# A change to a kernel

A Trainium2 kernel in raw Bass. Each change is traced through the code before it is run; then its result is given, and at the end why.

## The inputs

From the reference program:

~~~python
kernel_name = 'mk_xattn_ffn_d1_seqx_r4_8ee709'
~~~

The reference program's inputs, by name, type and shape:

~~~text
x: float32 [1, 2048, 256]
ctx_1024: float32 [1, 1601, 256]
mask_BxS2_ik0: int32 [1, 1601]
L0_xattn_Wq: float32 [256, 256]
L0_xattn_Wk: float32 [256, 256]
L0_xattn_Wv: float32 [256, 256]
L0_xattn_Wo: float32 [256, 256]
L0_xattn_Wg: float32 [256, 256]
L0_xattn_bg: float32 [256]
L0_ffn_gate_w: float32 [256, 8]
L0_ffn_w1: float32 [8, 256, 128]
L0_ffn_w2: float32 [8, 128, 256]
L0_ffn_w3: float32 [8, 256, 128]
~~~

## The kernel

This version passes the check below. Parts that the changes do not touch are left out, as marked.

~~~python
from contextlib import ExitStack
import numpy as np
import concourse.bass as bass
from concourse import mybir
F32 = mybir.dt.float32
BF16 = mybir.dt.bfloat16
F32R = mybir.dt.float32r
I32 = mybir.dt.int32
ALU = mybir.AluOpType
ACT = mybir.ActivationFunctionType
AX_X = mybir.AxisListType.X
P = 128
TOK, KEYS, D, H, DK = 2048, 1601, 256, 16, 16
E, HID = 8, 128
CH = 512
NC = TOK // CH
TPC = CH // P
NT = TOK // P
KT = (KEYS + P - 1) // P
KD = D // P
KP = 1602
G = H // 4
O_BANK = 7
ORDER = (1, 2, 3, 0)
POS = {c: p for p, c in enumerate(ORDER)}
NSLOT = 2
MASKED = -(2.0 ** 99)
FLOOR = -1.0e20
TINY = 1.0e-30
PASS = 1 / 2.4
READ_ACT, READ_DVE, SIGNAL, DRAIN = 50, 65, 30, 170
RELOAD, SWITCH, HOP, LOAD, PIECE = 107, 110, 2500, 9000, 3000
SPREAD = 0.6
AHEAD = 1000
TOLERANCE = 100
MOST = {"st": 3, "mx": 5}
PATIENCE = {"turn": 1000, "route": 3000, "project": 6000, "weights": 0, "feed": 4000}
EPS = 1e-5
VW = DK + 1
Y_BANKS = (5, 6)
Q_PARTS = (0, 0, 1)
K_PARTS = (0, 1, 0)
HALF = P // 2
HP = H // 2
GP = 2
ROW_MASK = len(Q_PARTS) * DK
ROW_MAX = ROW_MASK + 1
ROWS = ROW_MAX + 2
KEYS_OF = ((0, 1), (2,), (3,), ())
FIRST_M = (1, 0, 0, 0)
FIRST_TILE = (0, 8, 12, KT, KT)
ARRIVE = {"x": 5500, "wk": 6800, "wq": 8000, "wv": 12000, "wg": 18000, "ctx": (6800, 8500, 20000, 22000)}
def key_tiles(c):
    return min(TPC * (c + 1), KT)
def key_rows(j):
    return min(P, KEYS - P * j)
def chunk_keys(c):
    return min(CH, KEYS - CH * c)
def unit_width(n, j):
    return CH - max(0, P * (j - TPC * ORDER[n // G]))
def max_pieces(n):
# ... lines 62 to 73 left out
    return out
def early(e):
    return POS[e[3]] == 0 if e[1] == "q" else e[3] in KEYS_OF[0]
def fast(e):
    return early(e) and e[2] == 0
def on_dve(e):
    return e[0] == "norm" and e[1] == 0 and POS[e[2]] == 0
def projections(p):
# ... lines 82 to 86 left out
    if p == 0:
        select = {(w, k): [("sel", w, k, pair) for pair in range(4)] for w, k in (("k", 0), ("k", 1), ("q", c))}
        return [*norm, ("kq", "k", 0, 0), ("kq", "k", 0, 1), *select["k", 0], *turn, *select["k", 1], ("kq", "q", 0, c),
                ("kq", "k", 1, 0), *select["q", c], ("kq", "k", 1, 1), ("kload", p), ("kq", "q", 1, c), ("qload", p), *values, *gate]
# ... lines 91 to 93 left out
    half = len(values) // 2
    return [*steps, *values[:half], *turn, ("kq", "q", 0, c), ("kq", "q", 1, c), ("qload", p), *values[half:], *gate, ("sigmoid", c)]
def router(c):
    return [("gT", c, 0), ("gT", c, 1), ("wo", c, 0), ("wo", c, 1), ("bn", 1, c), ("stat", 1, c),
            ("norm", 1, c), ("xT1", c, 0), ("xT1", c, 1), ("logits", c), ("rexp", c), ("rank0", c), ("rank1", c),
            ("rank", c), ("sT", c)]
# ... lines 100 to 115 left out
def finish(c):
    return [(kind, c, part) for part in range(2) for kind in ("yT", "out")]
def consumer(e):
    kind = e[0]
    if kind == "kq":
        return "dve" if early(e) else "act"
    if kind == "sel":
        return ("act", "dve")[e[3] % 2]
    if kind in ("v", "xT0", "st", "mT", "sT"):
        return "act"
    if kind in ("gT", "xT1"):
        return "act" if POS[e[1]] < NC - 1 else "dve"
    return "dve" if kind in ("gate", "mx", "oT", "wo", "logits", "a", "b", "yT") else None
def pe_time(e):
    kind = e[0]
    if kind == "kq":
        return 8 * PASS * (chunk_keys(e[3]) if e[1] == "k" else CH)
    if kind == "st":
        return PASS * unit_width(e[2], e[3]) + 25
    if kind == "mx":
        return PASS * max_pieces(e[1])[e[2]][3] + 25
    if kind == "pv":
        return 4 * PASS * unit_width(e[2], e[3]) + 60
    return {"sel": 460, "v": 860, "gate": 1720, "wo": 1720, "xT0": 450, "xT1": 450, "gT": 450, "oT": 450, "sT": 450, "mT": 230,
            "logits": 900, "a": 1380, "b": 1380, "y": 1400, "yT": 500}.get(kind, 0)
def read_time(e):
    kind, per = e[0], (1 / 1.2, READ_ACT) if consumer(e) == "act" else (1 / 0.96, READ_DVE)
    if kind == "kq":
        return (2 if consumer(e) == "act" else 1) * (per[0] * (chunk_keys(e[3]) if e[1] == "k" else CH) + per[1])
    if kind == "st":
        return per[0] * unit_width(e[2], e[3]) + per[1]
    if kind == "mx":
        return per[0] * max_pieces(e[1])[e[2]][3] + per[1]
    if kind in ("v", "logits"):
        return per[0] * D + per[1]
    return per[0] * CH + per[1] + (450 if kind == "oT" else 90 if kind in ("a", "b", "wo", "gate", "yT") else 0)
ALONE = {"bn": ("dve", 750), "stat": ("dve", 1350), "mred": ("dve", 170),
# ... lines 153 to 155 left out
THEN = {"stat": 1050, "mred": 1100, "mT": 2300, "xs": 2300, "ws": 2700, "h": 1200, "hl": 1200, "gm": 750, "norm": 2100}
def make_plan():
# ... lines 158 to 182 left out
    due, before = {}, 0.0
# ... lines 184 to 193 left out
    def all_st(n):
        return [("st", last_unit[n], n, key_tiles(ORDER[n // G]) - 1, h) for h in range(4)]
    def needs(e):
# ... lines 197 to 201 left out
        if kind == "kq":
            return [("xT0", e[3], 1)] if e[1] == "q" else []
        if kind == "sel":
            return [("kq", e[1], 0, e[2])]
        if kind == "xT0":
# ... lines 207 to 217 left out
        if kind == "mx":
            p, g = e[1] // G, e[1] % G
            old = [("mred", e[1] - 2)] if e[1] >= 2 else []
            if p == 0 and g < 2:
                return [("sel", w, c, pair) for w, c in (("k", 0), ("k", 1), ("q", ORDER[0])) for pair in range(4)] + old
            return ([("kload", p)] if KEYS_OF[p] else []) + [("qload", p)] + old
        if kind == "mred":
# ... lines 225 to 279 left out
    def arrival(e):
        kind = e[0]
        if kind == "bn" and not e[1]:
            return ARRIVE["x"] if POS[e[2]] == 0 else 20000
        if kind == "kq":
            return ARRIVE["ctx"][e[3]] if e[1] == "k" else ARRIVE["wq"]
        return {"v": ARRIVE["wv"], "gate": ARRIVE["wg"]}.get(kind, 0)
# ... lines 287 to 313 left out
    def banks(e):
        return range(5) if feeding else range(7)
    def serve(engine, at, cost):
        free[engine] = max(free[engine], at) + cost
        return free[engine]
    def on_pool(e, at):
        begin = max(free["pool"], at)
        others["pool"].append((begin, len(plan), e))
        return serve("pool", at, THEN[e[0]])
    def on_sp(e, at):
        others["sp"].append((at, len(plan), e))
# ... lines 325 to 344 left out
    def put(e, at):
# ... lines 346 to 366 left out
        engine = consumer(e)
        if engine:
# ... lines 369 to 371 left out
            if kind == "kq":
# ... lines 373 to 375 left out
                at = serve("act", max(at, stage_free[ring]), 480) + 60
                if early(e):
                    at = serve("dve", at, 600)
                    over = at
# ... lines 380 to 393 left out
            done[e] = bank_free[b]
            if kind == "sel":
                stage_free[kq_index[(e[1], 0, e[2])]] = end
            elif kind == "mT":
# ... lines 398 to 403 left out
    def deadline(name, e, at):
        if name == "maxima" and e[1] >= G * (NC - 1):
            return first_at[e] + 5000
        if name in ("scores", "maxima") and consumer(e) and e[0] != "mT":
            return free[consumer(e)] - pe_time(e) - DRAIN - (AHEAD if name == "scores" else 0)
        if name == "values" and e[0] == "pv":
            more = sum(len(g) for g in streams["scores"] if g[0][1] <= e[1] + 1) if "scores" in streams else 0
            return free["act"] + more * 476 - pe_time(e) - 400
        if name == "project" and loads_made < 4:
            return first_at[e] + 500
        return first_at[e] + PATIENCE.get(name, 0)
# ... lines 415 to 443 left out
def half(e):
    return (e[4] if e[0] == "st" else max_pieces(e[1])[e[2]][1]) % 2 if e[0] in ("st", "mx") else 0
def build(nc, x, ctx_t, mask, wq_t, wk_t, wv_t, wo_t, wg_t, bg, gate_w, w1, w2, w3, out):
    plan, units, places, others = make_plan()
    item_at = {}
    for engine in ("act", "dve"):
# ... lines 450 to 457 left out
    first_st = next(e for e in plan if e[0] == "st")
    last_sel = [e for e in plan if e[0] == "sel"][-1]
    first_sel = next(e for e in plan if e[0] == "sel")
    last_mx = {e[1]: e for e in plan if e[0] == "mx"}
    early = [e for e in plan if e[0] in ("kq", "v", "xT0", "gate", "sel")]
    early_of = {engine: [e for e in early if consumer(e) == engine][-1] for engine in ("act", "dve")}
    sel_of = {engine: [e for e in plan if e[0] == "sel" and consumer(e) == engine][-1] for engine in ("act", "dve")}
    feed_at = {e[1:]: i for i, e in enumerate([e for e in plan if e[0] == "y"])}
    keys_done = G * (NC - 1) - 1
    with ExitStack() as ctx:
        def sb(name, shape, dt, stack=ctx):
            return stack.enter_context(nc.sbuf_tensor(name, shape, dt))
        def sem(name):
            return ctx.enter_context(nc.semaphore(name))
        def scratch(name, shape, dt):
            return nc.dram_tensor(name, shape, dt, kind="Internal").ap()
# ... lines 474 to 479 left out
        x_lo = sb("x_lo", [P, NC, TPC * D], F32R)
        qaug = sb("qaug", [P, 2, HP, CH], F32R)
        vaug = sb("vaug", [P, KT * H * VW + 16], F32)
        kaug0 = sb("kaug0", [P, HP, CH], F32R)
        probs = sb("probs", [P, NSLOT, 4, CH], F32)
        with ExitStack() as attention:
            kaug1 = sb("kaug1", [P, HP, KP - CH], F32R, attention)
        w_hi = sb("w_hi", [P, E, 3, D], F32R)
        x_hi = sb("x_hi", [P, 2, KD, CH], F32R)
        u_even = sb("u_even", [P, CH], F32)
        sb("spare", [P, HP * (KP - CH) - E * 3 * D - 2 * KD * CH - CH], F32)
        o_sb = sb("o_sb", [P, CH], F32)
        att_sb = sb("att_sb", [P, TPC, D], F32)
        att_t = sb("att_t", [P, KD, CH], F32)
        xn_sb = sb("xn_sb", [P, TPC, D], F32)
        wo_sb = sb("wo_sb", [P, KD, D], F32)
        gw_sb = sb("gw_sb", [P, KD, E], F32)
        ident = sb("ident", [P, P], F32)
        eye_b = sb("eye_b", [P, 3, P], BF16)
        tri_b = sb("tri_b", [P, 3, P], BF16)
        lower = sb("lower", [P, E, E], F32)
        pmax = sb("pmax", [P, 2, TPC, 4, 4], F32)
        rmax = sb("rmax", [P, 2, TPC * 4], F32)
        nmax = sb("nmax", [P, 2, TPC * 4], F32)
        nmax_b = sb("nmax_b", [P, 2, TPC, 2, 2, GP], BF16)
        m_row = sb("m_row", [8, CH], F32R)
        stat6 = sb("stat6", [P, TPC, 6], F32)
        stat2 = sb("stat2", [P, TPC, 2], F32)
        var_e = sb("var_e", [P, TPC], F32)
        rstd = sb("rstd", [P, TPC], F32)
        minus_half = sb("minus_half", [P, TPC], F32)
        rsum = sb("rsum", [P, TPC, 4], F32)
        rinv = sb("rinv", [P, TPC, 4], F32)
        r_max = sb("r_max", [P, TPC], F32)
        r_log = sb("r_log", [P, TPC, E], F32)
        r_exp = sb("r_exp", [P, TPC, E], F32)
        r_sum = sb("r_sum", [P, TPC], F32)
        r_inv = sb("r_inv", [P, TPC], F32)
        r_prob = sb("r_prob", [P, TPC, E], F32)
        r_gt, r_eq = (att_t[:, a, 0:TPC * E * E].rearrange("p (t i j) -> p t i j", t=TPC, i=E) for a in (0, 1))
        r_rank = sb("r_rank", [P, TPC, E], F32)
        scale_sb = sb("scale_sb", [P, TPC, E], F32)
        sT_sb = sb("sT_sb", [E, CH], F32)
        with ExitStack() as early:
            ctx_sb = sb("ctx_sb", [P, KD, KEYS], F32, early)
            wq_sb = sb("wq_sb", [P, KD, D], F32, early)
            wk_sb = sb("wk_sb", [P, KD, D], F32, early)
            wv_sb = sb("wv_sb", [P, KD, D], F32, early)
            wg_sb = sb("wg_sb", [P, KD, D], F32, early)
            xn_t = sb("xn_t", [P, KD, CH], F32, early)
            bg_sb = sb("bg_sb", [P, D], F32, early)
            stage = [sb(f"stage{s}", [P, 2, CH], F32R, early) for s in range(2)]
            rest = sb("rest", [P, CH], F32, early)
            sel = sb("sel", [P, 4, P], F32R, early)
            mark = sb("mark", [P, 2, P], F32R, early)
            spot = sb("spot", [P, 32], F32, early)
        with ExitStack() as raw:
            w_sb = sb("w_sb", [P, E, 3, D], F32, raw)
        w_lo = sb("w_lo", [P, E, 3, D], F32R)
        u_sb = (u_even, sb("u_odd", [P, CH], F32))
        v_sb = sb("v_sb", [P, 2, CH], F32)
        h_hi = sb("h_hi", [P, 2, CH], F32R)
        h_lo = sb("h_lo", [P, 2, CH], F32R)
        words = probs[:, :, :, :].rearrange("p s h q -> p (s h q)")
        y_sb = words[:, 0:4 * CH].rearrange("p (s a q) -> p s a q", s=2, a=KD)
        idle_rows = qaug[:, 1, :, :].rearrange("p h q -> p (h q)")
        aug_rows = idle_rows[0:ROWS - ROW_MASK, 0:KP]
        ones_all = idle_rows[:, KP:KP + CH]
        ones_row = ones_all[0:1, :]
        mask_i = words[:, 0:KEYS].bitcast(I32)
        scale_bc = qaug[:, 0, :, :].bitcast(F32)
        vflat = vaug[:, 0:KT * H * VW].rearrange("p (t h w) -> p t h w", t=KT, h=H)
        ident_b = eye_b[:, 1, :]
        psum = {i: ctx.enter_context(nc.psum_tensor(f"bank{i}", [P, CH], F32)) for i in range(8)}
        def bank_of(e):
            return psum[places[e][0]]
        def keys_at(b, rows, hp, k0, w):
            side = kaug0[b:b + rows, hp, k0:k0 + w] if k0 < CH else kaug1[b:b + rows, hp, k0 - CH:k0 - CH + w]
            return side
        def made(e):
            return (act_full if consumer(e) == "act" else dve_full), item_at[e] + 1
        def taken(e):
            return (act_read if consumer(e) == "act" else dve_read), item_at[e] + 1
        ld = {k: sem(f"ld_{k}") for k in ("wk", "wq", "wv", "wg", "bg", "wo", "gw", "mask", "w1", "w3", "w2")}
        ld_ctx = [sem(f"ld_ctx{i}") for i in range(NC)]
        ld_x = [sem(f"ld_x{i}") for i in range(NC)]
        consts = sem("consts")
        aug_src = sem("aug_src")
        spot_ready = sem("spot_ready")
        sel_ready = sem("sel_ready")
        aug_k = sem("aug_k")
        aug_q = sem("aug_q")
        v_ones = sem("v_ones")
        pmax_set = sem("pmax_set")
        bias_ready = sem("bias_ready")
        act_full = sem("act_full")
        act_read = sem("act_read")
        dve_full = sem("dve_full")
        dve_read = sem("dve_read")
        hi_ready = sem("hi_ready")
        lo_ready = sem("lo_ready")
        parts_out = [sem(f"parts_out{i}") for i in range(2)]
        k_landed = [sem(f"k_landed{i}") for i in range(NC)]
        q_landed = [sem(f"q_landed{i}") for i in range(NC)]
        var_ready = sem("var_ready")
        rstd_ready = sem("rstd_ready")
        xn_ready = sem("xn_ready")
        gate_ready = sem("gate_ready")
        pv_done = sem("pv_done")
        mx_reduced = sem("mx_reduced")
        nm_ready = sem("nm_ready")
        nm_step = sem("nm_step")
        m_landed = [sem(f"m_landed{i}") for i in range(4)]
# ... lines 593 to 612 left out
        def xn_user(i):
            second, c = next(k for k, at in norm_at.items() if at == i)
            return ("xT1" if second else "xT0", c, 1)
        def sel_dst(e):
            _, what, c, pair = e
            if what == "q":
                return qaug[:, 0, pair, :]
            return kaug0[:, pair, :] if c == 0 else kaug1[:, pair, CH * (c - 1):CH * c]
        def lower_part(engine, e):
            i, (_, what, m, c) = kq_at[e], e
            w = min(CH, KEYS - CH * c) if what == "k" else CH
            parts = stage[i % 2]
            engine.wait_ge(hi_ready, i + 1)
            if consumer(e) == "act":
                engine.wait_ge(*taken(e))
            left = rest[:, 0:w] if consumer(e) == "act" else bank_of(e)[:, 0:w]
            return engine.tensor_tensor(parts[:, 1, 0:w], left, parts[:, 0, 0:w], ALU.subtract)
        def lower_made(e):
            if consumer(e) == "dve":
                return taken(e)
            return lo_ready, sum(1 for other, i in kq_at.items() if consumer(other) == "act" and i <= kq_at[e])
        def parts_left(e):
            i = kq_at[e]
            return parts_out[i % 2], 16 * sum(1 for o, k in kq_at.items() if not fast(o) and k % 2 == i % 2 and k <= i)
        @block.sync
        def _(sp):
            def tiles(w):
                return w.rearrange("(a p) n -> p a n", p=P)
            def keys_in(c):
                k0, k1 = CH * c, min(CH * (c + 1), KEYS)
                sp.dma_start(ctx_sb[:, :, k0:k1], tiles(ctx_t)[:, :, k0:k1]).then_inc(ld_ctx[c], 16)
            def weights_in(name, dst, src):
                sp.dma_start(dst[:, :, :], tiles(src)).then_inc(ld[name], 16)
            def rows_in(c):
                xv = x.rearrange("(t p) d -> p t d", p=P)
                sp.dma_start(x_sb[:, TPC * c:TPC * (c + 1), :], xv[:, TPC * c:TPC * (c + 1), :]).then_inc(ld_x[c], 16)
            weights_in("wk", wk_sb, wk_t)
            keys_in(0)
            keys_in(1)
            sp.wait_ge(ld_ctx[0], 16)
            weights_in("wv", wv_sb, wv_t)
            sp.wait_ge(aug_src, 1)
            sp.wait_ge(bias_ready, 1)
            for half in range(2):
                b = HALF * half + ROW_MASK
                for dst, k0, w in ((kaug0[b:b + 3, 4:HP, :], 0, CH), (kaug1[b:b + 3, 4:HP, :], CH, KP - CH),
                                   (kaug1[b:b + 3, 0:4, CH:KP - CH], 2 * CH, KP - 2 * CH)):
                    sp.dma_start(dst.bitcast(F32), aug_rows[:, k0:k0 + w].bitcast(F32).unsqueeze(1).to_broadcast([3, 4, w])).then_inc(aug_k, 16)
                for dst, hps in ((qaug[b:b + 1, 0, 4:HP, :], 4), (qaug[b:b + 1, 1, :, :], HP)):
                    sp.dma_start(dst.bitcast(F32), ones_row.bitcast(F32).unsqueeze(1).to_broadcast([1, hps, CH])).then_inc(aug_q, 16)
            weights_in("wg", wg_sb, wg_t)
            keys_in(2)
            rows_in(ORDER[1])
            keys_in(3)
            weights_in("wo", wo_sb, wo_t)
            weights_in("gw", gw_sb, gate_w)
            rows_in(ORDER[2])
            rows_in(ORDER[3])
            for e in others["sp"]:
                kind = e[0]
                if kind == "kq":
                    i, (_, what, m, c) = kq_at[e], e
                    w = min(CH, KEYS - CH * c) if what == "k" else CH
                    parts = k_parts if what == "k" else q_parts
                    sp.wait_ge(hi_ready, i + 1)
                    sp.wait_ge(*lower_made(e))
                    sp.dma_start(parts[:, P * m:P * (m + 1), CH * c:CH * c + w].rearrange("a p q -> p a q"),
                                 stage[i % 2][:, :, 0:w].bitcast(F32)).then_inc(parts_out[i % 2], 16)
                elif kind in ("kload", "qload"):
                    p, what = e[1], kind[0]
                    chunks = KEYS_OF[p] if what == "k" else (ORDER[p],)
                    for c in chunks:
                        for m in range(FIRST_M[p], 2):
                            sp.wait_ge(*parts_left(("kq", what, m, c)))
                    if what == "q" and p == 1:
                        sp.wait_ge(aug_k, 96)
                        sp.wait_ge(aug_q, 64)
                        sp.wait_ge(*made(last_sel))
                    if what == "q" and p >= 2:
                        sp.wait_ge(*made(last_st[last_unit[G * (p - 1) - 1]]))
                    hp0 = 4 * FIRST_M[p]
                    for r in range(len(Q_PARTS)):
                        for half in range(2):
                            b = HALF * half + DK * r
                            for c in chunks:
                                w = min(CH, KEYS - CH * c) if what == "k" else CH
                                if what == "q":
                                    dst = qaug[b:b + DK, p % 2, hp0:HP, :]
                                elif c == 0:
                                    dst = kaug0[b:b + DK, hp0:HP, :]
                                else:
                                    dst = kaug1[b:b + DK, hp0:HP, CH * (c - 1):CH * (c - 1) + w]
                                src = (k_parts[K_PARTS[r]] if what == "k" else q_parts[Q_PARTS[r]])[:, CH * c:CH * c + w]
                                sp.dma_start(dst.bitcast(F32), src.rearrange("(h b d) q -> b d h q", b=2, d=DK)[half][:, hp0:HP]
                                             ).then_inc((k_landed if what == "k" else q_landed)[p], 16)
                elif kind == "prologue_end":
                    for engine in ("act", "dve"):
                        sp.wait_ge(*taken(early_of[engine]))
                    for s in range(2):
                        sp.wait_ge(*parts_left([o for o in kq_list if not fast(o) and kq_at[o] % 2 == s][-1]))
                    for part, name, src in ((0, "w1", w1), (1, "w3", w3)):
                        dst = w_sb[:, :, part, :].rearrange("p e (a h) -> p e a h", a=KD)
                        for a in range(KD):
                            sp.dma_start(dst[:, :, a, :], src[:, P * a:P * (a + 1), :].rearrange("e p h -> p e h")
                                         ).then_inc(ld[name], 16)
                    sp.dma_start(w_sb[:, :, 2, :], w2.rearrange("e h d -> h e d")).then_inc(ld["w2"], 16)
                elif kind == "sT":
                    c = e[1]
                    sp.wait_ge(*taken(e))
                    sp.dma_start(s_dram[:, CH * c:CH * (c + 1)], sT_sb[:, :]).then_inc(s_stored[c], 16)
                elif kind == "sload":
                    _, c, ex = e
                    if ex == 0:
                        sp.wait_ge(s_stored[c], 16)
                    if POS[c] == 0:
                        sp.wait_ge(*made(last_st[last_unit[keys_done]]))
                    else:
                        sp.wait_ge(*taken(("b", ORDER[POS[c] - 1], ex)))
                    sp.dma_start(scale_bc[:, ex, :], s_dram[ex:ex + 1, CH * c:CH * (c + 1)].partition_broadcast(P)
                                 ).then_inc(s_landed[ex], 16)
                elif kind == "out":
                    _, c, part = e
# ... lines 735 to 739 left out
        def _(pool):
            def select(dst, src, pattern, base, mult, op, fill):
                return pool.affine_select(out=dst, in_=src, compare_op=op, fill=fill, base=base,
                                          pattern=pattern, channel_multiplier=mult)
            pool.memset(aug_rows.bitcast(F32), 1.0).then_inc(aug_src, 1)
            pool.memset(ones_all.bitcast(F32), 1.0).then_inc(aug_src, 1)
            pool.memset(ident[:, :], 0.0).then_inc(consts, 1)
            pool.memset(minus_half[:, :], -0.5).then_inc(consts, 1)
            pool.memset(sel[:, :, :].bitcast(F32), 0.0).then_inc(sel_ready, 1)
            pool.memset(mark[:, :, :].bitcast(F32), 0.0).then_inc(sel_ready, 1)
            pool.wait_ge(consts, 2)
            select(ident[:, :], ident[:, :], [[-1, P]], 0, 1, ALU.not_equal, 1.0).then_inc(consts, 1)
            marks = mark[:, :, :].bitcast(F32).rearrange("p a (b r) -> p a b r", b=2)
            pool.wait_ge(sel_ready, 2)
            pool.memset(marks[:, 0, :, ROW_MASK:ROW_MAX], 1.0).then_inc(sel_ready, 1)
            pool.memset(marks[:, 1, :, ROW_MAX:ROWS], 1.0).then_inc(sel_ready, 1)
            pool.wait_ge(spot_ready, 1)
            places_of = sel[:, :, :].rearrange("p s (b r d) -> p s b r d", b=2, r=HALF // DK)
            own = spot[:, :].rearrange("p (b d) -> p b d", b=2)
            for s, parts in ((0, K_PARTS), (2, Q_PARTS)):
# ... lines 760 to 766 left out
            for i in range(3):
                select(eye_b[:, i, :], eye_b[:, i, :], [[-1, P]], HALF * (i - 1), 1, ALU.not_equal, 1.0).then_inc(consts, 1)
                select(tri_b[:, i, :], tri_b[:, i, :], [[-1, P]], HALF * (i - 1), 1, ALU.is_ge, MASKED).then_inc(consts, 1)
            select(lower[:, :, :], lower[:, :, :], [[1, E], [-1, E]], 0, 0, ALU.is_gt, 0.0).then_inc(consts, 1)
            norms = 0
            for e in others["pool"]:
# ... lines 773 to 830 left out
                elif kind == "mT":
# ... lines 832 to 834 left out
                    for half in range(2):
                        for part in range(2):
                            row, at = HALF * half + ROW_MAX + part, 4 * half + GP * part
                            pool.dma_start(qaug[row:row + 1, p % 2, GP * g:GP * (g + 1), :].bitcast(F32),
                                         m_row[at:at + GP, :].bitcast(F32)).then_inc(m_landed[n % 4], 16)
                elif kind == "gm":
# ... lines 841 to 850 left out
        def _(act):
# ... lines 852 to 858 left out
            for e in plan:
                kind = e[0]
                if kind == "kq":
# ... lines 862 to 864 left out
                    if i >= 2:
                        was = kq_list[i - 2]
                        act.wait_ge(*(made(("sel", was[1], was[3], 3)) if fast(was) else parts_left(was)))
                    act.activation(stage[i % 2][:, 0, 0:w], bank_of(e)[:, 0:w], ACT.Copy).then_inc(hi_ready, 1)
                    if consumer(e) == "act":
                        if lower_made(e)[1] > 1:
                            act.wait_ge(lo_ready, lower_made(e)[1] - 1)
                        act.activation(rest[:, 0:w], bank_of(e)[:, 0:w], ACT.Copy).then_inc(act_read, 1)
                elif kind == "sel" and consumer(e) == "act":
                    act.wait_ge(*made(e))
                    act.activation(sel_dst(e), bank_of(e)[:, :], ACT.Copy).then_inc(act_read, 1)
# ... lines 876 to 880 left out
                    act.wait_ge(*made(e))
                    act.activation(vflat[0:r, t, :, 0:DK], bank_of(e)[0:r, 0:D].rearrange("p (h d) -> p h d", h=H),
                                   ACT.Copy).then_inc(act_read, 1)
                elif kind == "xT0":
                    _, c, half = e
                    if POS[c]:
                        act.wait_ge(*made(("gate", ORDER[POS[c] - 1], 1)))
                    act.wait_ge(*made(e))
                    dst = xn_t[:, :, :].rearrange("p a (t q) -> p t a q", q=P)[:, 2 * half:2 * half + 2, :, :]
                    act.activation(dst, bank_of(e)[:, :].rearrange("p (t a q) -> p t a q", t=2, a=KD),
                                   ACT.Copy).then_inc(act_read, 1)
                elif kind == "xT1" and consumer(e) == "act":
                    _, c, half = e
                    act.wait_ge(gated, G * (POS[c] + 1))
                    act.wait_ge(*made(e))
                    dst = gate_sb[:, c, :].rearrange("p (a t q) -> p t a q", a=KD, q=P)[:, 2 * half:2 * half + 2, :, :]
                    act.activation(dst, bank_of(e)[:, :].rearrange("p (t a q) -> p t a q", t=2, a=KD),
                                   ACT.Copy).then_inc(act_read, 1)
                elif kind == "gT" and consumer(e) == "act":
                    _, c, half = e
                    if POS[c]:
                        act.wait_ge(*made(("wo", ORDER[POS[c] - 1], 1)))
                        act.wait_ge(scale_ready, POS[c])
                    act.wait_ge(*made(e))
                    dst = att_t[:, :, :].rearrange("p a (t q) -> p t a q", q=P)[:, 2 * half:2 * half + 2, :, :]
                    act.activation(dst, bank_of(e)[:, :].rearrange("p (t a q) -> p t a q", t=2, a=KD),
                                   ACT.Copy).then_inc(act_read, 1)
                elif kind == "sigmoid":
                    for c in ORDER[0:2] if POS[e[1]] == 1 else (e[1],):
                        act.wait_ge(*taken(("gate", c, 1)))
                        act.activation(gate_sb[:, c, :], gate_sb[:, c, :], ACT.Sigmoid).then_inc(gate_ready, 1)
                elif kind == "ocopy":
                    n = e[1]
                    act.wait_ge(pv_done, last_unit[n] + 1)
                    if n >= 1:
                        act.wait_ge(*made(("oT", n - 1)))
                    act.activation(o_sb[:, :], psum[O_BANK][:, :], ACT.Copy).then_inc(o_copied, 1)
                elif kind == "st":
                    _, u, n, j, h = e
                    off = max(0, P * (j - TPC * ORDER[n // G]))
                    rows = key_rows(j)
                    if e == first_st:
                        act.wait_ge(aug_k, 96)
                        act.wait_ge(aug_q, 64)
                    act.wait_ge(*made(e))
                    if u >= NSLOT:
                        act.wait_ge(pv_done, u - NSLOT + 1)
                    act.activation(probs[0:rows, u % NSLOT, h, off:CH], bank_of(e)[0:rows, off:CH], ACT.Exp,
                                   scale=DK ** -0.5).then_inc(act_read, 1)
                elif kind == "mT":
                    n = e[1]
                    act.wait_ge(*made(e))
                    if n:
                        act.wait_ge(m_landed[(n - 1) % 4], 64 * ((n - 1) // 4 + 1))
                    act.activation(m_row[:, :], bank_of(e)[0:8, 0:CH // 2].bitcast(BF16), ACT.Copy).then_inc(act_read, 1)
                elif kind == "sT":
                    c = e[1]
                    act.wait_ge(*made(e))
                    if POS[c]:
                        act.wait_ge(s_stored[ORDER[POS[c] - 1]], 16)
                    act.activation(sT_sb[:, :], bank_of(e)[0:E, :], ACT.Copy).then_inc(act_read, 1)
                elif kind == "rexp":
                    c = e[1]
                    act.wait_ge(r_log_ready, POS[c] + 1)
                    act.activation(r_exp[:, :, :], r_log[:, :, :], ACT.Exp).then_inc(r_exp_ready, 1)
                elif kind == "xs":
                    c = e[1]
                    act.wait_ge(*taken(("xT1", c, 1)))
                    if POS[c] == 0:
                        act.wait_ge(*made(last_st[last_unit[keys_done]]))
                        act.wait_ge(*made(last_mx[keys_done]))
                    elif POS[c] >= 2:
                        act.wait_ge(*made(("b", ORDER[POS[c] - 2], E - 1)))
                    act.activation(x_hi[:, POS[c] % 2, :, :], gate_sb[:, c, :].rearrange("p (a q) -> p a q", a=KD),
                                   ACT.Copy).then_inc(x_hi_ready, 1)
                elif kind == "h":
                    _, c, ex = e
                    i = feed_at[(c, ex)]
                    act.wait_ge(*taken(("a", c, ex)))
                    act.activation(u_sb[i % 2][:, :], u_sb[i % 2][:, :], ACT.Silu).then_inc(silu_done, 1)
                elif kind == "ycopy":
                    c = e[1]
                    act.wait_ge(y_full, E * (POS[c] + 1))
                    act.wait_ge(pv_done, len(units))
                    if POS[c] >= 2:
                        act.wait_ge(*made(("yT", ORDER[POS[c] - 2], 1)))
                    for a in range(KD):
# ... lines 968 to 976 left out
        def _(dve):
            steps = [0]
            def step(ins):
                ins.then_inc(dve_step, 1)
                steps[0] += 1
                dve.wait_ge(dve_step, steps[0])
# ... lines 983 to 986 left out
            for pair in range(4):
                row, w = 32 * pair, 2 * CH if pair else KEYS
                dve.tensor_scalar(idle_rows[row:row + 1, 0:w], mask_i[row:row + 1, 0:w], 0, MASKED,
                                  ALU.is_equal, ALU.mult).then_inc(bias_ready, 1)
            dve.wait_ge(consts, 3)
            dve.tensor_reduce(spot[:, :], ident[:, :].rearrange("p (a j) -> p j a", a=4), AX_X, ALU.add).then_inc(spot_ready, 1)
            norms = 0
            for e in plan:
# ... lines 995 to 998 left out
                if kind == "kq" and consumer(e) == "dve":
                    lower_part(dve, e).then_inc(dve_read, 1)
                elif kind == "sel" and consumer(e) == "dve":
                    dve.tensor_copy(sel_dst(e), bank[:, :]).then_inc(dve_read, 1)
                elif kind == "bn":
# ... lines 1004 to 1029 left out
                elif kind == "xT1" and consumer(e) == "dve":
                    _, c, half = e
                    dve.wait_ge(gated, G * (POS[c] + 1))
                    dst = gate_sb[:, c, :].rearrange("p (a t q) -> p t a q", a=KD, q=P)[:, 2 * half:2 * half + 2, :, :]
                    dve.tensor_copy(dst, bank[:, :].rearrange("p (t a q) -> p t a q", t=2, a=KD)).then_inc(dve_read, 1)
                elif kind == "gT" and consumer(e) == "dve":
                    _, c, half = e
                    dve.wait_ge(*made(("wo", ORDER[POS[c] - 1], 1)))
                    dst = att_t[:, :, :].rearrange("p a (t q) -> p t a q", q=P)[:, 2 * half:2 * half + 2, :, :]
                    dve.tensor_copy(dst, bank[:, :].rearrange("p (t a q) -> p t a q", t=2, a=KD)).then_inc(dve_read, 1)
                elif kind == "gate":
                    _, c, half = e
                    if (POS[c], half) == (0, 0):
                        dve.wait_ge(ld["bg"], 16)
                    dve.tensor_tensor(gate_sb[:, c, CH * half:CH * (half + 1)].rearrange("p (t d) -> p t d", t=2),
                                      bank[:, :].rearrange("p (t d) -> p t d", t=2),
                                      bg_sb[:, :].unsqueeze(1).to_broadcast([P, 2, D]), ALU.add).then_inc(dve_read, 1)
                elif kind == "mx":
                    _, n, k = e
# ... lines 1049 to 1058 left out
                elif kind == "oT":
# ... lines 1060 to 1066 left out
                    dve.tensor_tensor(att_sb[:, :, 64 * g:64 * (g + 1)].rearrange("p t (h d) -> p t h d", h=4),
                                      view[:, :, :, 0:DK], rinv[:, :, :].unsqueeze(3).to_broadcast([P, TPC, 4, DK]),
                                      ALU.mult).then_inc(dve_read, 1)
                elif kind == "wo":
# ... lines 1071 to 1075 left out
                elif kind == "logits":
                    c = e[1]
                    view = bank[:, 0:TPC * E].rearrange("p (t e) -> p t e", t=TPC)
                    step(dve.tensor_reduce(r_max[:, :], view, AX_X, ALU.max))
                    dve.tensor_tensor(r_log[:, :, :], view, r_max[:, :].unsqueeze(2).to_broadcast([P, TPC, E]),
                                      ALU.subtract).then_inc(r_log_ready, 1)
                    dve.wait_ge(r_log_ready, POS[c] + 1)
                    dve.memset(r_sum[:, :], 0.0).then_inc(dve_read, 1)
                elif kind == "rank0":
# ... lines 1085 to 1089 left out
                    step(dve.tensor_tensor(r_prob[:, :, :], r_exp[:, :, :],
                                           r_inv[:, :].unsqueeze(2).to_broadcast([P, TPC, E]), ALU.mult))
                elif kind == "rank1":
                    c = e[1]
                    dve.wait_ge(*made(("wo", c, 1)))
                    four = [P, TPC, E, E]
                    other = r_prob[:, :, :].unsqueeze(2).to_broadcast(four)
                    own = r_prob[:, :, :].unsqueeze(3).to_broadcast(four)
                    dve.tensor_tensor(r_gt[:, :, :, :], other, own, ALU.is_gt).then_inc(dve_step, 1)
                    dve.tensor_tensor(r_eq[:, :, :, :], other, own, ALU.is_equal).then_inc(dve_step, 1)
                    steps[0] += 2
                    dve.wait_ge(dve_step, steps[0])
                elif kind == "rank":
# ... lines 1103 to 1105 left out
                    step(dve.tensor_tensor(r_eq[:, :, :, :], r_eq[:, :, :, :],
                                           lower[:, :, :].unsqueeze(1).to_broadcast(four), ALU.mult))
                    step(dve.tensor_tensor(r_gt[:, :, :, :], r_gt[:, :, :, :], r_eq[:, :, :, :], ALU.add))
                    step(dve.tensor_reduce(r_rank[:, :, :], r_gt[:, :, :, :], AX_X, ALU.add))
# ... lines 1110 to 1132 left out
        def _(pe):
            def make(e):
                was = places[e][1]
                if was:
                    pe.wait_ge(*taken(was))
                return bank_of(e)
            def contract(dst, lhs, rhs):
                for a in range(KD):
                    last = pe.matmul(dst, lhs(a), rhs(a), start=(a == 0), stop=(a == KD - 1))
                return last
            for e in plan:
                kind = e[0]
                if kind == "kq":
# ... lines 1146 to 1158 left out
                    contract(bank[:, 0:w], lambda a: wt[:, a, P * m:P * (m + 1)],
                             lambda a: moving[:, a, :]).then_inc(made(e)[0], 1)
                elif kind == "sel":
                    _, what, c, pair = e
                    of = ("kq", what, 0, c)
# ... lines 1164 to 1172 left out
                    for part in range(2):
                        pe.matmul(bank, sel[rows, s + part, :], stage[i % 2][rows, part, :], start=(part == 0), stop=False)
                    one = slice(32 * pair, 32 * pair + 1)
                    if what == "k":
                        pe.matmul(bank, mark[one, 0, :], idle_rows[one, CH * c:CH * (c + 1)], start=False, stop=False)
                    pe.matmul(bank, mark[one, 1 if what == "k" else 0, :], ones_all[one, :], start=False, stop=True).then_inc(made(e)[0], 1)
                elif kind == "v":
                    t = e[1]
                    r = key_rows(t)
                    if t == 0:
                        pe.wait_ge(ld["wv"], 16)
                    bank = make(e)
                    contract(bank[0:r, 0:D], lambda a: ctx_sb[:, a, P * t:P * t + r],
                             lambda a: wv_sb[:, a, :]).then_inc(act_full, 1)
                elif kind in ("xT0", "xT1"):
                    _, c, half = e
                    first = kind == "xT0"
                    if first and POS[c] == 0:
                        pe.wait_ge(consts, 3)
                    pe.wait_ge(xn_ready, norm_at[(0 if first else 1, c)] + 1)
                    bank = make(e)
                    for t in range(2):
                        for a in range(KD):
                            last = pe.transpose(bank[:, P * (2 * t + a):P * (2 * t + a + 1)],
                                                xn_sb[:, 2 * half + t, P * a:P * (a + 1)], ident[:, :])
                    last.then_inc(made(e)[0], 1)
                elif kind == "gate":
                    _, c, half = e
                    if (POS[c], half) == (0, 0):
                        pe.wait_ge(ld["wg"], 16)
                    bank = make(e)
                    for t in range(2):
                        tile = P * (2 * half + t)
                        last = contract(bank[:, D * t:D * (t + 1)], lambda a: xn_t[:, a, tile:tile + P],
                                        lambda a: wg_sb[:, a, :])
                    last.then_inc(dve_full, 1)
                elif kind == "mx":
                    _, n, k = e
                    p, g = n // G, n % G
                    c = ORDER[p]
                    qt, h, k0, w, diagonal, _ = max_pieces(n)[k]
                    if e == first_mx[n]:
                        if n == 0:
                            pe.wait_ge(consts, 13)
                            for engine in ("act", "dve"):
                                pe.wait_ge(*taken(sel_of[engine]))
                        if g == 2 * (1 - min(p, 1)):
                            pe.wait_ge(q_landed[p], 32 * len(Q_PARTS))
                            if KEYS_OF[p]:
                                pe.wait_ge(k_landed[p], 32 * len(K_PARTS) * len(KEYS_OF[p]))
                        if n == 2:
                            pe.wait_ge(aug_k, 96)
                            pe.wait_ge(aug_q, 64)
                    bank = make(e)
                    d = P * (TPC * c + qt) - k0
                    hp, side = 2 * g + h // 2, h % 2
                    b = HALF * side
                    last = pe.matmul(bank[:, 0:w], qaug[b:b + ROW_MAX, p % 2, hp, P * qt:P * (qt + 1)],
                                     keys_at(b, ROW_MAX, hp, k0, w), start=True, stop=not diagonal)
                    if diagonal:
                        for a in range(2):
                            last = pe.matmul(bank[:, d:w], eye_b[b:b + HALF, a + 1 - side, :],
                                             tri_b[b:b + HALF, a + 1 - side, 0:w - d], start=False, stop=(a == 1))
                    last.then_inc(dve_full, 1)
                elif kind == "mT":
                    n = e[1]
                    pe.wait_ge(nm_ready, n + 1)
                    bank = make(e)[0:8, 0:CH // 2].bitcast(BF16)
                    for t in range(TPC):
                        last = pe.transpose(bank[:, P * t:P * (t + 1)],
                                            nmax_b[:, n % 2, t, :, :, :].rearrange("p b a r -> p (b a r)"), ident_b)
                    last.then_inc(act_full, 1)
                elif kind == "st":
                    _, u, n, j, h = e
                    p, g = n // G, n % G
                    c = ORDER[p]
                    off = max(0, P * (j - TPC * c))
                    r = key_rows(j)
                    hp, side = 2 * g + h // 2, h % 2
                    b = HALF * side
                    if e == first_of[n]:
                        pe.wait_ge(m_landed[n % 4], 64 * (n // 4 + 1))
                    diagonal = j >= TPC * c
                    bank = make(e)
                    last = pe.matmul(bank[0:r, off:CH], keys_at(b, ROWS, hp, P * j, r),
                                     qaug[b:b + ROWS, p % 2, hp, off:CH], start=True, stop=not diagonal)
                    if diagonal:
                        for a in range(2):
                            q0 = off + HALF * a
                            last = pe.matmul(bank[0:r, q0:q0 + HALF], tri_b[b:b + HALF, a + 1 - side, 0:r],
                                             eye_b[b:b + HALF, a + 1 - side, HALF * a:HALF * (a + 1)],
                                             start=False, stop=(a == 1))
                    last.then_inc(act_full, 1)
                elif kind == "pv":
                    _, u, n, j = e
                    c, g = ORDER[n // G], n % G
# ... lines 1269 to 1339 left out
                elif kind == "y":
# ... lines 1341 to 1348 left out
                    for a in range(KD):
                        hi, lo = (w[:, ex, 2, P * a:P * (a + 1)] for w in (w_hi, w_lo))
                        dst = psum[Y_BANKS[a]][:, :]
                        pe.matmul(dst, hi, h_hi[:, i % 2, :], start=(ex == 0), stop=False)
                        pe.matmul(dst, lo, h_hi[:, i % 2, :], start=False, stop=False)
                        last = pe.matmul(dst, hi, h_lo[:, i % 2, :], start=False, stop=(ex == E - 1))
                    last.then_inc(y_full, 1)
                elif kind == "yT":
# ... lines 1357 to 1365 left out
def kernel(x, ctx_1024, mask_BxS2_ik0, L0_xattn_Wq, L0_xattn_Wk, L0_xattn_Wv, L0_xattn_Wo, L0_xattn_Wg, L0_xattn_bg,
# ... lines 1367 to 1387 left out
    args = [nc.dram_tensor(k, a.shape, mybir.dt.from_np(a.dtype), kind="ExternalInput").ap() for k, a in arrays.items()]
    out = nc.dram_tensor("out", (TOK, D), F32, kind="ExternalOutput").ap()
# ... lines 1390 to 1393 left out
~~~

## The check

Each version is built for the chip and then run in the instruction-level simulator with its race detector on. The run must end, and the outputs must be finite and agree with the reference within bounds. A version can fail by a data race, a semaphore race, a deadlock, NaN or inf, wrong values, a read of memory that it has not written, or a refusal by the build. The simulator fills memory that was never written with NaN and refuses most reads of bytes that still belong to an earlier tile.

## Change 1, to the kernel above

~~~diff
--- before.py
+++ after.py
@@ -530,8 +530,6 @@
             bg_sb = sb("bg_sb", [P, D], F32, early)
             stage = [sb(f"stage{s}", [P, 2, CH], F32R, early) for s in range(2)]
             rest = sb("rest", [P, CH], F32, early)
-            sel = sb("sel", [P, 4, P], F32R, early)
-            mark = sb("mark", [P, 2, P], F32R, early)
             spot = sb("spot", [P, 32], F32, early)
         with ExitStack() as raw:
             w_sb = sb("w_sb", [P, E, 3, D], F32, raw)
@@ -546,6 +544,8 @@
         aug_rows = idle_rows[0:ROWS - ROW_MASK, 0:KP]
         ones_all = idle_rows[:, KP:KP + CH]
         ones_row = ones_all[0:1, :]
+        sel = idle_rows[:, KP + CH:KP + 2 * CH].rearrange("p (s j) -> p s j", s=4)
+        mark = idle_rows[:, KP + 2 * CH:KP + 2 * CH + 2 * P].rearrange("p (s j) -> p s j", s=2)
         mask_i = words[:, 0:KEYS].bitcast(I32)
         scale_bc = qaug[:, 0, :, :].bitcast(F32)
         vflat = vaug[:, 0:KT * H * VW].rearrange("p (t h w) -> p t h w", t=KT, h=H)
@@ -658,8 +658,8 @@
                 for dst, k0, w in ((kaug0[b:b + 3, 4:HP, :], 0, CH), (kaug1[b:b + 3, 4:HP, :], CH, KP - CH),
                                    (kaug1[b:b + 3, 0:4, CH:KP - CH], 2 * CH, KP - 2 * CH)):
                     sp.dma_start(dst.bitcast(F32), aug_rows[:, k0:k0 + w].bitcast(F32).unsqueeze(1).to_broadcast([3, 4, w])).then_inc(aug_k, 16)
-                for dst, hps in ((qaug[b:b + 1, 0, 4:HP, :], 4), (qaug[b:b + 1, 1, :, :], HP)):
-                    sp.dma_start(dst.bitcast(F32), ones_row.bitcast(F32).unsqueeze(1).to_broadcast([1, hps, CH])).then_inc(aug_q, 16)
+                sp.dma_start(qaug[b:b + 1, 0, 4:HP, :].bitcast(F32),
+                             ones_row.bitcast(F32).unsqueeze(1).to_broadcast([1, 4, CH])).then_inc(aug_q, 16)
             weights_in("wg", wg_sb, wg_t)
             keys_in(2)
             rows_in(ORDER[1])
@@ -686,8 +686,12 @@
                             sp.wait_ge(*parts_left(("kq", what, m, c)))
                     if what == "q" and p == 1:
                         sp.wait_ge(aug_k, 96)
-                        sp.wait_ge(aug_q, 64)
+                        sp.wait_ge(aug_q, 32)
                         sp.wait_ge(*made(last_sel))
+                        for half in range(2):
+                            b = HALF * half + ROW_MASK
+                            sp.dma_start(qaug[b:b + 1, 1, :, :].bitcast(F32),
+                                         kaug0[ROW_MAX:ROW_MAX + 1, 4:5, :].bitcast(F32).to_broadcast([1, HP, CH])).then_inc(aug_q, 16)
                     if what == "q" and p >= 2:
                         sp.wait_ge(*made(last_st[last_unit[G * (p - 1) - 1]]))
                     hp0 = 4 * FIRST_M[p]
@@ -921,7 +925,7 @@
                     rows = key_rows(j)
                     if e == first_st:
                         act.wait_ge(aug_k, 96)
-                        act.wait_ge(aug_q, 64)
+                        act.wait_ge(aug_q, 32)
                     act.wait_ge(*made(e))
                     if u >= NSLOT:
                         act.wait_ge(pv_done, u - NSLOT + 1)
@@ -1222,6 +1226,8 @@
                                 pe.wait_ge(k_landed[p], 32 * len(K_PARTS) * len(KEYS_OF[p]))
                         if n == 2:
                             pe.wait_ge(aug_k, 96)
+                            pe.wait_ge(aug_q, 32)
+                        if n == G:
                             pe.wait_ge(aug_q, 64)
                     bank = make(e)
                     d = P * (TPC * c + qt) - k0
~~~

### Trace

1. Hunks in order.
   - (a) `sel` ([P,4,P] F32R) and `mark` ([P,2,P] F32R) leave the `early` stack, so `spot` moves down there.
   - (b) `sel` and `mark` become views of `idle_rows`, that is slot 1 of `qaug`.
   - (c) The early ones DMAs keep only slot 0 (`qaug[b:b+1, 0, 4:HP, :]`). Slot 1 row b is no longer filled there, and `aug_q` reaches 32 instead of 64.
   - (d) At `qload` with p == 1, the `aug_q` wait drops to 32. Two new DMAs fill `qaug[b:b+1, 1, :, :]` from `kaug0[49:50, 4:5, :]`, each adding 16 to `aug_q`.
   - (e) ACT at `first_st` waits for `aug_q` 32.
   - (f) PE waits for 32 at n == 2 and for 64 at n == G (4).

2. Hunk (a), space. Per-partition offsets from the start of the `early` region: ctx_sb 12808, four weights to 21024, xn_t to 25120, bg_sb to 26144, stage to 34336, rest to 36384. `spot` was at 39456..39584 and is now at 36384..36512. The later tenants are w_sb and then w_lo to 24576, u_odd to 26624, v_sb to 30720, h_hi to 34816 and h_lo to 38912. Space use falls.
   Does `spot` now collide with `h_lo`? Yes in bytes, so order matters. `spot` is written by DVE (`then_inc(spot_ready, 1)`) and read by Pool after `pool.wait_ge(spot_ready, 1)` to make `sel`. `h_lo` is filled during feed-forward, from values that come after the PE's `a`/`b` products, themselves behind the sel matmuls in PE order. The sel matmuls need the finished `sel`; their exact wait is in left-out lines. The old `sel` and `mark` lay at 36384..39456, mostly under the same `h_lo`, and their last reader was later than Pool's read of `spot`.

3. Hunk (b), geometry. `idle_rows` has HP*CH = 8*512 = 4096 columns. aug_rows and the bias use 0..1602, `ones_all` 1602..2114, `sel` 2114..2626 (4*128) and `mark` 2626..2882 (2*128). All are disjoint and inside the row. The dtype is F32R as before. `sel[rows, s + part, :]` and `mark[one, 0, :]` keep their partitions and a unit innermost step, so the stationary operands are unchanged in kind. `sel[:, :, :].bitcast(F32)` on a view is the form already used by `ones_all.bitcast(F32)`.

4. Who else writes those columns while `sel` lives? DVE's bias writes rows 0, 32, 64 and 96 over columns 0..1601 or 0..1024 only. The Pool memsets of `aug_rows` and `ones_all` end at column 2114. The old early DMA to `qaug[b:b+1, 1, :, :]` would have put ones over rows 48 and 112 of `sel` and `mark`; hunk (c) removes exactly that one. What remains early goes to slot 0.

5. Initialisation. `pool.memset(sel...)` and `pool.memset(mark...)` each raise `sel_ready`, and `pool.wait_ge(sel_ready, 2)` precedes the mark writes. These run under the same names and the same order, so no column of either view is read unwritten on the Pool side.

6. When does slot 1 get overwritten? `qload` with p = 1 has FIRST_M[1] = 0, so it writes all eight hp on rows 0..47 and 64..111, and the new DMAs write rows 48 and 112. All follow `sp.wait_ge(*made(last_sel))`. That increment sits on the closing matmul of the last sel in plan order, and the Trainium skill's TensorE page says MATMULs start and complete in program order. Every read of `sel`, `mark`, `idle_rows` and `ones_all` by sel items is therefore finished.
   Other writers are the `mT` DMAs to rows 49, 50, 113 and 114 of slot p % 2. For slot 1 these start with n = 4, after its maxima on PE, which come after the `q_landed[1]` wait. This closes.

7. Is the new source really a row of ones? The early loop with b = 48 copies three aug rows to `kaug0[48:51, 4:HP, :]`. Row 0 holds the mask bias, and rows 1 and 2 hold the memset 1.0. Partition 49 (ROW_MAX = 48+1) therefore holds row 1, which is ones for columns 0..511. hp 4 is inside 4:HP. Had the source been partition 48 it would have been the bias; it is not.
   Later writers of kaug0: `sel_dst` uses pairs 0..3 only, so hp 0..3; `kload` uses rows DK*r..DK*r+15, at most 47 (or 111). Row 49 at hp 4 stays as written. The write is complete, since `sp.wait_ge(aug_k, 96)` covers 2*3*16 = 96.

8. Shape. `kaug0[49:50, 4:5, :]` is [1,1,512], broadcast to [1,8,512]. The destination `qaug[b:b+1,1,:,:]` is [1,8,512]. Both are viewed as F32, so there is no cast on the SP queue. The DMA page allows a repeated source, and each destination element is named once.
   The old source `ones_row` lies in partition 0 of slot 1, which the q loads issued right afterwards overwrite. Would the new DMAs race with those? They read partition 49 of another tensor, so they do not.

9. Early reads of slot 1. The early DMAs in hunk (c) read `aug_rows` and `ones_row`, within rows 0..2. The q loads to rows 0..15 wait for `aug_k` 96 and `aug_q` 32, which is both remaining early DMAs at 16 each. 32 is the exact full count, as the skill requires for DMA landing.

10. Semaphore `aug_q`. Its increments are 16+16 early and 16+16 late. SP issues the late pair only after its own `aug_q` wait at 32, so no late increment can help anyone reach 32: the waits by SP, ACT and PE at 32 can be met only by the early pair. PE's 64 needs all four. There is no clear on it.

11. Readers of row 48.
   - p = 0, n = 0, 1: hp 0..3 of slot 0 come from the sel copies (the `mark` row times ones), behind the `sel_of` waits.
   - n = 2, 3: hp 4..7 come from the early DMAs. PE now waits for 32 at n == 2, before the first mx there.
   - p = 1: slot 1 row 48 is read first by mx with n = 4. `if n == G` sits under `e == first_mx[n]`, so the wait comes before that matmul. The st items with n = 4 come later still, behind `m_landed`.
   - p = 3: slot 1 again; `qload` rewrites rows 0..47 and 64..111 only, so the ones stay.
   - p = 2: slot 0, unaffected.

12. Could the 64 wait hang? At n = 4 PE already waits for `q_landed[1]` at 32*3 = 96, and SP issues those loads right after the ones DMAs. The new DMAs need only waits that SP already had. The late increments therefore come no later in SP's queue than what PE already needs, and no cycle is added.

13. ACT's 32 at `first_st`: the first scores belong to p = 0 and use slot 0 only, so the slot-1 ones are not needed there. The `half` and `b` reused by the new SP loop are reassigned by the following loops before use.

14. Weighing. No fault was found. The riskiest new access is the ones and q loads overwriting slot 1, where `sel` and `mark` now live; `sp.wait_ge(*made(last_sel))` closes it. The new source row is closed by `aug_k` 96 and by the row order of `aug_rows`. The residue of doubt lies in left-out lines, mainly the sel waits on PE and the writer of `h_lo` over `spot`. The forecast is a pass.

Verdict before the run: it passes the check (chance of passing: 88 in 100).

### Result

The version passed the check. It also gave the right result on a Trainium2 chip.

## Why change 1 passed

A near version failed with a data race:

~~~text
RaceCondition: Single-core race (core 0)
WRITE(qaug) without proper synchronization with prior op WRITE(qaug) which is Pool instruction #9, but this WRITE is only synchronized with Pool instructions through #6. The current op is SDMA packets on HWDGE queue of SP (qSPDynamicHW) engines 0,1,2,3,4,5,6,7 (#8 on engine 0).
Prior Instruction I-290 :  PL Memset out=[dt.float32@qaug_set+6210:[[8192, 128], [1, 512]]] mode=Const constant=0  update:S[sel_ready]++1
[cut]
~~~

From that version to this one:

~~~diff
--- before.py
+++ after.py
@@ -659,6 +659,6 @@
                                    (kaug1[b:b + 3, 0:4, CH:KP - CH], 2 * CH, KP - 2 * CH)):
                     sp.dma_start(dst.bitcast(F32), aug_rows[:, k0:k0 + w].bitcast(F32).unsqueeze(1).to_broadcast([3, 4, w])).then_inc(aug_k, 16)
-                for dst, hps in ((qaug[b:b + 1, 0, 4:HP, :], 4), (qaug[b:b + 1, 1, :, :], HP)):
-                    sp.dma_start(dst.bitcast(F32), ones_row.bitcast(F32).unsqueeze(1).to_broadcast([1, hps, CH])).then_inc(aug_q, 16)
+                sp.dma_start(qaug[b:b + 1, 0, 4:HP, :].bitcast(F32),
+                             ones_row.bitcast(F32).unsqueeze(1).to_broadcast([1, 4, CH])).then_inc(aug_q, 16)
             weights_in("wg", wg_sb, wg_t)
             keys_in(2)
@@ -687,6 +687,10 @@
                     if what == "q" and p == 1:
                         sp.wait_ge(aug_k, 96)
-                        sp.wait_ge(aug_q, 64)
+                        sp.wait_ge(aug_q, 32)
                         sp.wait_ge(*made(last_sel))
+                        for half in range(2):
+                            b = HALF * half + ROW_MASK
+                            sp.dma_start(qaug[b:b + 1, 1, :, :].bitcast(F32),
+                                         kaug0[ROW_MAX:ROW_MAX + 1, 4:5, :].bitcast(F32).to_broadcast([1, HP, CH])).then_inc(aug_q, 16)
                     if what == "q" and p >= 2:
                         sp.wait_ge(*made(last_st[last_unit[G * (p - 1) - 1]]))
@@ -922,5 +926,5 @@
                     if e == first_st:
                         act.wait_ge(aug_k, 96)
-                        act.wait_ge(aug_q, 64)
+                        act.wait_ge(aug_q, 32)
                     act.wait_ge(*made(e))
                     if u >= NSLOT:
@@ -1223,4 +1227,6 @@
                         if n == 2:
                             pe.wait_ge(aug_k, 96)
+                            pe.wait_ge(aug_q, 32)
+                        if n == G:
                             pe.wait_ge(aug_q, 64)
                     bank = make(e)
~~~

The place most easily broken is the filling of slot 1 of `qaug`, where `sel` and `mark` now live: rows 48 and 112 of that slot must hold ones before p = 1 is used, yet those rows belong to `sel` and `mark` until the last selection matmul has read them.

The line that holds it is `sp.wait_ge(*made(last_sel))`. It now stands before both new DMAs. The source moved as well, to partition 49 of `kaug0`, hp 4, complete once `aug_k` reaches 96.

The near version kept the early DMA to `qaug[b:b + 1, 1, :, :]`, issued after only `ld_ctx[0]`, `aug_src` and `bias_ready`. The message names a Pool memset at offset 6210 with 512 columns: 4096 + 1602 + 512 = 6210, so it is the `sel` memset. Counting Pool's memsets, #9 as `sel` makes #6 `ones_all`. The writing DMA used eight engines, which fits a destination of one partition with eight `hp` blocks (`HP` = 8), since the DMA page ties the engine count to the slowest dimension whose size is not 1. That pair is therefore well pinned.

The rule, from the message and the code, is that in this kernel, with no barrier between, an SP DMA writing bytes an earlier Pool write owns needs a wait covering that write. The moved DMA has it through the chain that ends at `last_sel`.

The trace in hindsight. Steps 4 and 6 decided it: step 4 saw that the old early DMA "would have put ones over rows 48 and 112", which is the near version's race, and step 6 closed the moved write with `made(last_sel)`. Recounted and correct: `aug_k` 96, `aug_q` 32 and 64, `q_landed[1]` 96, `spot` at 36384, `h_lo` at 34816 to 38912.

Step 2 rested on left-out lines for the wait of the selection matmuls and for the writer of `h_lo` over `spot`. The pass settles both for the simulator, and the chip gave the right result.

To carry over. When scratch buffers are moved into an idle slot of another tensor, list every early DMA that already fills rows of that slot. Each one that writes bytes of the scratch must either go or, with no barrier between, be issued behind a wait that covers the last reader of the scratch, from a source that nothing overwrites before the DMA has read it.
